# A change to a kernel

A Trainium2 kernel in raw Bass. Each change is traced through the code before it is run; then its result is given, and at the end why.

## The inputs

From the reference program:

~~~python
kernel_name = 'mk_flamingo_gated_d4_seqx_r8_3b4ec9'
~~~

The reference program's inputs, by name, type and shape:

~~~text
x: float32 [4, 512, 128]
ctx_1024: float32 [4, 77, 128]
mask_Bx1xSxS2_ff0: float32 [4, 1, 512, 77]
mask_1x1xSxS2_ik1: int32 [1, 1, 512, 77]
mask_Bx1x1xS2_fk0: float32 [4, 1, 1, 77]
g_xattn: float32 [4]
g_ffn: float32 [4]
L0_xattn_Wq: float32 [128, 128]
L0_xattn_bq: float32 [128]
L0_xattn_Wk: float32 [128, 128]
L0_xattn_bk: float32 [128]
L0_xattn_Wv: float32 [128, 128]
L0_xattn_bv: float32 [128]
L0_xattn_Wo: float32 [128, 128]
L0_xattn_bo: float32 [128]
L0_ffn_w_gate: float32 [352, 128]
L0_ffn_w_up: float32 [352, 128]
L0_ffn_w_down: float32 [128, 352]
L1_xattn_wo_w: float32 [128, 128]
L1_xattn_wo_b: float32 [128]
L1_ffn_router_w: float32 [8, 128]
L1_ffn_router_b: float32 [8]
L1_ffn_w1: float32 [8, 128, 512]
L1_ffn_b1: float32 [8, 512]
L1_ffn_w2: float32 [8, 512, 128]
L1_ffn_b2: float32 [8, 128]
L1_ffn_gamma: float32 [128]
L1_ffn_beta: float32 [128]
L2_xattn_Wq: float32 [8, 8]
L2_xattn_Wk: float32 [8, 8]
L2_xattn_Wv: float32 [8, 8]
L2_xattn_Wo: float32 [128, 128]
L2_xattn_bo: float32 [128]
L2_ffn_weight: float32 [128, 128]
L2_ffn_bias: float32 [128]
L3_xattn_WQ: float32 [128, 128]
L3_xattn_WK: float32 [128, 128]
L3_xattn_WV: float32 [128, 128]
L3_xattn_WO: float32 [128, 128]
L3_ffn_router_w: float32 [16, 128]
L3_ffn_bias: float32 [16]
L3_ffn_gate_w: float32 [16, 128, 128]
L3_ffn_up_w: float32 [16, 128, 128]
L3_ffn_down_w: float32 [16, 128, 128]
L3_ffn_sh_gate_w: float32 [128, 256]
L3_ffn_sh_up_w: float32 [128, 256]
L3_ffn_sh_down_w: float32 [256, 128]
~~~

## The kernel

This version passes the check below. Parts that the changes do not touch are left out, as marked.

~~~python
from contextlib import ExitStack
import numpy as np
import concourse.bass as bass
from concourse import mybir
F32 = mybir.dt.float32
F32R = mybir.dt.float32r
BF16 = mybir.dt.bfloat16
I32 = mybir.dt.int32
ALU = mybir.AluOpType
ACT = mybir.ActivationFunctionType
AX_X = mybir.AxisListType.X
B, S, D = 4, 512, 128
K = 77
H, DH = 16, 8
P = 128
TPB = S // P
T = B * TPB
L = 4
N = L * B
G = 4
HG = H // G
GK = HG * K
FI = 352
FQ = [(0, 128), (128, 128), (256, 96)]
F1 = 512
NE = 16
NG, EPG, TKG, TOPK = 4, 4, 2, 4
NX = NE + 2
CH = [(0, 110), (110, 88), (198, 110)]
RUNS = [(0, 0, 77, 0, 0), (1, 0, 33, 0, 77), (1, 33, 77, 1, 0), (2, 0, 44, 1, 44), (2, 44, 77, 2, 0), (3, 0, 77, 2, 33)]
NCH = 3 * G
VC = 18
NV = 4 * G
PAIRS = [(0, 0), (0, 1), (1, 1), (1, 2)]
ORDER = [(2 * f + i, j) for f in range(2) for i, j in ((0, 0), (0, 1), (1, 0), (1, 1), (0, 2), (1, 2))]
QUADS = [((0, 0, 0), (0, 1, 1), (1, 0, 0), (1, 1, 1)), ((0, 0, 1), (0, 1, 2), (1, 0, 1), (1, 1, 2))]
PTR = 8
def pos_of(g, j): return ORDER.index((g, j))
HEADS = (1, 2, 3)
def units_of(l, k, c):
    if l in HEADS and k == -1:
        return [(1, u) for u in range(3 * c - 24, min(3 * c - 21, 10))] if c >= 8 else []
    if k == -1 and c > 5:
        return [(1, u) for u in (range(2) if c == 6 else range(2 * c - 14, 2 * c - 12) if c > 7 else ())]
    first = 10 if k == 0 else 0
    return [(k + 1, u) for u in range(first + 3 * c, min(first + 3 * c + 3, 4 * TPB))] if 0 <= k + 1 < B else []
def quads_with(q): return 4 * (q // NCH) + 2 * (q % NCH // 6) + (1 if q % NCH % 6 in (0, 2) else 2)
KS = 98
SHARED = [NE, NE + 1]
STEPS = [(b, e) for b in (0, 1) for e in SHARED] + [(b, e) for b in (0, 1) for e in range(NE)] \
    + [(b, e) for b in (2, 3) for e in SHARED + list(range(NE))]
# ... lines 52 to 65 stand in the diff
def up_bank(n): return 2 + (n + 2) % 3
def sum_bank(b): return 5 + b % 2
EPS = 1e-5
EXP_BITS = 0x7F800000
RSQRT_GUESS = float(0x5F3759DF)
SCALE = [8.0 ** -0.5, 1.0, 128.0 ** -0.5, 8.0 ** -0.5]
R_BV, R_BO0, R_BO1, R_B2, R_GAM, R_BET, R_BO2, R_FB2 = range(8)
def program(nc, a, out):
    with ExitStack() as ctx:
        def sb(name, shape, dt=F32):
            return ctx.enter_context(nc.sbuf_tensor(name, shape, dt))
        def sem(name):
            return ctx.enter_context(nc.semaphore(name))
        ps = ctx.enter_context(nc.psum_tensor("ps", [P, 8, 512], F32))
        x = sb("x", [P, T, D])
        xn = sb("xn", [P, T, D])
        xnT = sb("xnT", [P, B, S])
        ident = sb("ident", [P, P])
        identb = sb("identb", [P, P], BF16)
        wp = sb("wp", [P, 11, P])
        cst = sb("cst", [P, 97])
        headsel, groupsel, pick = cst[:, 0:16], cst[:, 16:20], cst[:, 20:21]
        bq, bk, b1 = cst[:, 21:25], cst[:, 25:29], cst[:, 29:33]
        l2rep = cst[:, 33:57].rearrange("p (w e) -> p w e", w=3)
        gates, wr, rbias = cst[:, 57:65], cst[:, 65:81], cst[:, 81:97]
        l2w = sb("l2w", [P, 3, P])
        rows = sb("rows", [P, 8, D])
        tg = sb("tg", [P, 8])
        ctxT = sb("ctxT", [P, B * K])
        with ExitStack() as lent:
            kcH = lent.enter_context(nc.sbuf_tensor("kcH", [P, L, B * K], F32R))
            kcL = lent.enter_context(nc.sbuf_tensor("kcL", [P, L, B * K], F32R))
        dwH = sb("dwH", [P, NX, P], F32R)
        sb("gap0", [P, 160])
        with ExitStack() as lent:
            vs = lent.enter_context(nc.sbuf_tensor("vs", [K, N, D], F32))
            m2T = lent.enter_context(nc.sbuf_tensor("m2T", [P, S], BF16))
        with ExitStack() as lent:
            dwS = lent.enter_context(nc.sbuf_tensor("dwS", [P, NX, P], F32))
        dwL = sb("dwL", [P, NX, P], F32R)
        m3f = sb("m3f", [P, B, K])
        m3h = sb("m3h", [P, B, K], F32R)
        repb = sb("repb", [P, GK], BF16)
        yb = sb("yb", [P, TPB, D])
        st = sb("st", [P, T, 6])
        mv = sb("mv", [P, T, 2])
        var = sb("var", [P, T])
        nhv = sb("nhv", [P, T])
        nt = sb("nt", [P, T])
        rs = sb("rs", [P, T])
        rd = sb("rd", [P, T])
        nsh = sb("nsh", [P, T])
        kmH = sb("kmH", [P, 2, GK], F32R)
        kmL = sb("kmL", [P, 2, GK], F32R)
        hiT = sb("hiT", [P, 2, S], F32R)
        loT = sb("loT", [P, 2, S], F32R)
        mraw = sb("mraw", [P, 2, TPB, H])
        mhl = sb("mhl", [P, G, 2, HG, TPB])
        mT = sb("mT", [P, 2, P], F32R)
        o_sb = sb("o_sb", [P, 2, S])
        rden = sb("rden", [P, 2, 4 * TPB, 2])
        att = sb("att", [P, TPB, D])
        attT = sb("attT", [P, S])
        qw = sb("qw", [P, 2, S])
        qs = sb("qs", [P, 2, 44])
        qs2 = sb("qs2", [P, 2, 2, 32])
        hscale = sb("hscale", [P, 2, 44])
        am = sb("am", [P, 16])
        w8 = sb("w8", [P, P])
        w8b = sb("w8b", [P, P], BF16)
        w8T = sb("w8T", [P, P], BF16)
        x8b = sb("x8b", [P, TPB, D], BF16)
        x8T = sb("x8T", [P, 2, S], BF16)
        y8 = sb("y8", [P, TPB, D], BF16)
# ... lines 140 to 213 left out
        stats_ready, xn_ready, rstd_ready, xT_ps, xT_ready = [sem(n) for n in (
            "stats_ready", "xn_ready", "rstd_ready", "xT_ps", "xT_ready")]
# ... lines 216 to 242 left out
        LN_ORDER = [(n, b) for n in range(4) for b in range(B)] \
# ... lines 244 to 246 left out
        SHIFTED = [(n, b) for n in (1, 2) for b in range(B)] + LN_ORDER[4 * B:6 * B] + [(7, b) for b in range(B)]
        BY_POOL = [m for m in LN_ORDER if m not in OWN]
        def shift_count(m): return [k for k in SHIFTED if (k in OWN) == (m in OWN)].index(m) + 1
# ... lines 250 to 258 left out
            def link(ins):
                n[0] += 1
                ins.then_inc(chain, 1)
                eng.wait_ge(chain, n[0])
            return link
        T_LN = [0, 2, 3, 4, 6, 7]
        def nT(t, b): return 4 * T_LN.index(t) + b
# ... lines 266 to 272 left out
        def values_out(eng, l):
# ... lines 274 to 277 left out
            for h, k0, k1, j, r0 in RUNS:
                m, c = PAIRS.index((h // 2, j)), h % 2 * DH
# ... lines 280 to 296 left out
        def _(sp):
# ... lines 298 to 341 left out
                             x[:, b * TPB:(b + 1) * TPB, :]).then_inc(stored, 16)
            def next_mask(i):
                if i >= 1:
                    sp.wait_ge(m1_taken, i)
                if i == 0:
                    sp.dma_start(m1s[:, 0:GK], a["rep"]).then_inc(ld_m1, 16)
                elif i <= B:
                    sp.dma_start(m1s[0:K, :], a["m1T"][i - 1]).then_inc(ld_m1, 16)
                else:
                    sp.dma_start(m1s[0:K, :].bitcast(I32), a["m2T"]).then_inc(ld_m1, 16)
            sp.wait_ge(const_set, 3)
            next_mask(0)
            def key_constants(r, done):
                sp.dma_start(KG[96:P, r, :, :].rearrange("p g k -> p (g k)").bitcast(F32), kst).then_inc(done, 16)
            keys_out(0)
            sp.wait_ge(ld_neg, 16)
            key_constants(0, neg_first)
            keys_out(1)
            keys_in(0)
            queries_in(0)
            key_constants(1, neg_in)
            key_constants(2, neg_in)
            keys_in(1)
            queries_in(1)
            ffn0_weights()
            maxima_in(sp, 0, (0, 1))
            values_in(0)
            values_in(1)
            keys_out(2)
            keys_in(2)
            values_in(2)
            sp.dma_start(m3f[:, :, :], a["m3"].partition_broadcast(P)).then_inc(ld_const, 16)
            sp.dma_start(repb[:, :], a["repb"]).then_inc(ld_const, 16)
            sp.dma_start(w1s[:, :], a["w1"]).then_inc(ld_ffn1, 16)
            sp.dma_start(w2s[:, :, :], a["w2"].rearrange("(c p) d -> p c d", p=P)).then_inc(ld_ffn1, 16)
            sp.dma_start(w8[:, :], a["w8"]).then_inc(ld_ffn1, 16)
            for l in range(L):
                for k in range(-2, B):
                    if k + 2 < B and l * B + k + 2 >= 2:
                        queries_in(l * B + k + 2)
                    if l == 0 and k in (-1, 1, 3):
                        next_mask((k + 3) // 2)
                    if 0 <= k + 1 < B and l * B + k + 1 > 0:
                        maxima_in(sp, l * B + k + 1, range(G))
                    if l == 1 and k in (-1, 1):
                        next_mask(4 + (k + 1) // 2)
                    if l == 2 and k == -1:
                        sp.wait_ge(f1_ps, B)
                        sp.dma_start(mst[:, :, :], a["moe_gate"]).then_inc(ld_moe, 16)
                        sp.dma_start(low[:, :, :], a["low"].partition_broadcast(P)).then_inc(ld_moe, 16)
                    if l == 2 and k == 1:
                        sp.wait_ge(moe_lo, 1)
                        sp.dma_start(mst[:, :, :], a["moe_up"]).then_inc(ld_moe, 16)
                    if k >= 0 and l * B + k + 3 < N:
                        keys_out(l * B + k + 3)
                        keys_in(l * B + k + 3)
                    if k == 0 and l + 1 < L:
                        sp.dma_start(v_parts[l + 1], a["vn"].unsqueeze(1).to_broadcast([P, B, NV * VC])).then_inc(v_fill[l + 1], 16)
                    if k == 1 and l + 1 < L:
                        values_out(sp, l + 1)
                    if k >= 0 and l * B + k + 3 < N:
                        values_in(l * B + k + 3)
                    if l == 3 and k == 0:
                        sp.dma_start(dwS[:, :, :], a["moe_down"]).then_inc(ld_down, 16)
            def weights_in(b, e):
                k = b * NE + e
                if e == 0:
                    sp.wait_ge(cT_ready, b + 1)
                    sp.dma_start(c_parts[b].rearrange("e (t p) -> t e p", p=P), cT[:, b % 2, :]).then_inc(c_out[b], 16)
                    sp.wait_ge(c_out[b], 16)
                if k >= CRING:
                    sp.wait_ge(sc_done, k - CRING + 1)
                else:
                    sp.wait_ge(st_ps, NCH * N)
                sp.dma_start(cb[:, k % CRING, :], c_parts[b, e].partition_broadcast(P)).then_inc(cb_in[k % CRING], 16)
# ... lines 417 to 423 stand in the diff
        @block.gpsimd
        def _(pool):
            link = linker(pool, pool_chain)
            pool.memset(wst[:, 0:2, 2, :], 0.0).then_inc(const_set, 1)
            pool.memset(m1s[:, :], 0.0).then_inc(const_set, 1)
            pool.memset(PT[:, :, :], 0.0).then_inc(const_set, 1)
            pool.wait_ge(const_set, 3)
            pool.memset(QG[96:P, 2, :, :].bitcast(F32), 1.0).then_inc(const_set, 1)
            pool.wait_ge(const_set, 4)
            def key_rows(n):
                l, b = n // B, n % B
                pool.wait_ge(k_lo, l + 1)
                if n >= 2:
                    pool.wait_ge(k_out[n % 2], 32 * (n // 2))
                for dst, src in ((kmH, kcH), (kmL, kcL)):
                    last = pool.tensor_tensor(
                        dst[:, n % 2, :].rearrange("p (h k) -> p h k", k=K),
                        src[:, l, b * K:(b + 1) * K].bitcast(F32).unsqueeze(1).to_broadcast([P, HG, K]),
                        groupsel[:, :].unsqueeze(2).to_broadcast([P, HG, K]), ALU.mult)
                last.then_inc(km_ready, 1)
            def split_maxima(n):
                pool.wait_ge(max_done, 4 * TPB * (n + 1))
                if n >= 1:
                    pool.wait_ge(mT_ps, n)
                m = mraw[:, n % 2, :, :].rearrange("p i (g h) -> p g h i", h=HG)
                link(pool.tensor_copy(mhl[:, :, 0, :, :].bitcast(F32R), m))
                pool.tensor_tensor(mhl[:, :, 1, :, :].bitcast(F32R), m, mhl[:, :, 0, :, :], ALU.subtract).then_inc(m_split, 1)
            def mask_parts(i):
                pool.wait_ge(ld_m1, 16 * (i + 1))
                if i == 0:
                    pool.tensor_copy(rep[:, :], m1s[:, 0:GK]).then_inc(m1_taken, 1)
                elif i <= B:
                    hi, lo = m1_of(i - 1)
                    link(pool.tensor_copy(hi[:, (i - 1) % 2, :], m1s[:, :]))
                    pool.tensor_tensor(lo[:, (i - 1) % 2, :], m1s[:, :], hi[:, (i - 1) % 2, :].bitcast(F32), ALU.subtract).then_inc(m1_taken, 1)
                else:
                    pool.tensor_scalar(m2T[:, :], m1s[:, :].bitcast(I32), 0.0, -1e20, ALU.is_equal, ALU.mult).then_inc(m1_taken, 1)
            def last_masks():
                pool.wait_ge(ld_const, 48)
                link(pool.tensor_scalar(m3f[:, :, :], m3f[:, :, :], -1e9 / SCALE[3], None, ALU.mult))
                link(pool.tensor_copy(m3h[:, :, :], m3f[:, :, :]))
                link(pool.tensor_scalar(m3h[:, :, :], m3h[:, :, :].bitcast(F32), pick[:, 0:1], None, ALU.mult))
                pool.tensor_tensor(m3f[:, :, :], m3f[:, :, :], m3h[:, :, :].bitcast(F32), ALU.subtract).then_inc(m3_scaled, 1)
                pool.wait_ge(m3_scaled, 1)
            def mask_rows(n):
                pool.wait_ge(st_ps, NCH * (n - 2))
                pool.wait_ge(rstd_ready, ln_count[0])
                pool.wait_ge(m_split, n - 1)
                pool.tensor_copy(KG[96:98, n % 3, :, :].rearrange("p g (h k) -> p (g h) k", k=K),
                                 m3f[96:98, n % B, :].unsqueeze(1).to_broadcast([2, H, K])).then_inc(m3_rows, 1)
                pool.wait_ge(m3_rows, n - 3 * B + 1)
            def split_experts(hi, lo, n):
                pool.wait_ge(ld_moe, 16 * (2 + n))
                pool.tensor_copy(hi[:, :, :], mst[:, :, :]).then_inc(moe_split, 1)
                pool.wait_ge(moe_split, n + 1)
                pool.tensor_tensor(lo[:, :, :], mst[:, :, :], hi[:, :, :].bitcast(F32),
                                   ALU.subtract).then_inc(moe_lo, 1)
            def split_down(j):
                if j == 0:
                    pool.wait_ge(ld_down, 16)
                    pool.wait_ge(km_ready, N)
                s = slice(6 * j, 6 * j + 6)
                pool.tensor_copy(dwH[:, s, :], dwS[:, s, :]).then_inc(dw_hi, 1)
                pool.wait_ge(dw_hi, j + 1)
                pool.tensor_tensor(dwL[:, s, :], dwS[:, s, :], dwH[:, s, :].bitcast(F32), ALU.subtract).then_inc(dw_lo, 1)
            ln_count = [0]
            def refine(m, nb=1):
                b = m[1]
                s = slice(b * TPB, (b + nb) * TPB)
                v, t, y = nhv[:, s], nt[:, s], rs[:, s]
                ln_count[0] += nb
                pool.wait_ge(stats_ready, LN_ORDER.index(m) + nb)
                for step in range(3):
                    link(pool.tensor_tensor(t, v, y, ALU.mult))
                    link(pool.tensor_tensor(t, t, y, ALU.mult))
                    link(pool.tensor_scalar(t, t, 1.5, None, ALU.add))
                    ins = pool.tensor_tensor(y, y, t, ALU.mult)
# ... lines 501 to 506 stand in the diff
                pool.wait_ge(rstd_ready, BY_POOL.index(m) + 1)
                link(pool.tensor_tensor(nsh[:, s], mv[:, s, 0], rs[:, s], ALU.mult))
                pool.tensor_scalar(nsh[:, s], nsh[:, s], -1.0, None, ALU.mult).then_inc(nsh_ready, 1)
            def work_of(j):
                v, nb = job_of(j)
                w = [qw[:, i, 0:nb * 16].rearrange("p (b e) -> p b e", e=16) for i in range(2)]
                s = [qs2[:, j % 2, i, 0:nb].unsqueeze(2).to_broadcast([P, nb, 16]) for i in range(2)]
                return v, w, s
            def quantise_begun(j):
                v, w, s = work_of(j)
                pool.wait_ge(z_scales, j + 1)
                if j >= 1:
                    wait_job(pool, j - 1)
                pool.tensor_tensor(w[0], v, s[1], ALU.mult).then_inc(z_scaled, 1)
            def quantise_ended(j):
                v, w, s = work_of(j)
                pool.wait_ge(z_steps, j + 1)
                link(pool.tensor_tensor(w[0], w[0], w[1], ALU.add))
                link(pool.tensor_tensor(w[0], w[0], w[1], ALU.subtract))
                pool.tensor_tensor(v, w[0], s[0], ALU.mult).then_inc(wq_ready if j < 3 else xq_done, 1)
            def multiply(j):
                h = fh[:, j % 3, :, :].rearrange("p t (n e) -> p (t n) e", e=16)
                v = qh[:, j % 2, 0, :].rearrange("p (n e) -> p n e", e=16)
                pool.wait_ge(hq_scaled, j + 1)
                pool.tensor_tensor(h, v, hscale[:, j % 2, :].unsqueeze(2).to_broadcast([P, 44, 16]),
                                   ALU.mult).then_inc(hq_done, 1)
            pool.wait_ge(ld_const, 16)
            key_rows(0)
            for w in range(3):
                last = pool.tensor_tensor(
                    l2w[:, w, :].rearrange("p (h e) -> p h e", e=DH),
                    l2rep[:, w:w + 1, :].to_broadcast([P, H, DH]),
                    headsel[:, :].unsqueeze(2).to_broadcast([P, H, DH]), ALU.mult)
            last.then_inc(l2w_ready, 1)
            key_rows(1)
            refine((0, 2), 2)
            pool.wait_ge(ld_ident, 16)
            pool.tensor_copy(identb[:, :], ident[:, :]).then_inc(const_set, 1)
            key_rows(2)
            for l in range(L):
                for k in range(-2, B + 1):
                    n = l * B + k
                    if l == 0 and k == 1:
                        quantise_begun(2)
                        quantise_ended(2)
                    if 0 <= k < B and n + 2 < N and n + 2 >= 3 * B:
                        mask_rows(n + 2)
                    if 0 <= k < B and n + 3 < N:
                        key_rows(n + 3)
                    if 0 <= k + 1 < B:
                        split_maxima(n + 1)
                    if l == 0 and k == 0:
                        for j in range(2):
                            quantise_begun(j)
                            quantise_ended(j)
                    if l == 0 and k in (2, 3):
                        quantise_begun(k + 1)
                        quantise_ended(k + 1)
                    if l == 0 and k == B:
                        multiply(0)
                    if l == 2 and k == -1:
                        refine((5, B - 1))
                        shift((5, B - 1))
                    if l == 0 and k in (-1, 1, 3):
                        mask_parts((k + 1) // 2)
                    if l == 1 and k in (-1, 0, 2):
                        mask_parts((3, 4, 0, 5)[k + 1])
                    if l == 1 and k == 1:
                        last_masks()
                    if l == 2 and k == 0:
# ... lines 577 to 583 stand in the diff
                    if l == 3 and 1 <= k <= 3:
                        split_down(k - 1)
                if l == 0:
                    for j in range(1, T // 2):
                        multiply(j)
                if l == 1:
                    for m in LN_ORDER[4 * B:6 * B]:
                        if m not in OWN and m != (5, B - 1):
                            refine(m)
                            shift(m)
                if l == 3:
                    for n, (b, e) in enumerate(STEPS):
                        if e < NE:
                            k = b * NE + e
# ... lines 598 to 603 stand in the diff
            act.dma_start(cst[:, :], a["cst"]).then_inc(ld_const, 16)
            act.dma_start(ident[:, :], a["ident"]).then_inc(ld_ident, 16)
            def kv_out(l):
                act.wait_ge(kv_ps, 2 * l + 1)
                act.activation(kcH[:, l, :], ps[:, 4 + l % 2, 0:B * K], ACT.Identity,
                               bias=bk[:, l:l + 1]).then_inc(k_hi, 1)
                act.wait_ge(kv_ps, 2 * l + 2)
                dst = vs[:, l * B:(l + 1) * B, :]
                act.activation(dst, ps[0:K, 6 + l % 2, :].rearrange("p (b d) -> p b d", b=B), ACT.Identity).then_inc(v_evac, 1)
            act.wait_ge(ld_const, 16)
            act.activation(tg[:, :], gates, ACT.Tanh).then_inc(tg_ready, 1)
            kv_out(0)
            act.dma_start(rows[:, :, :], a["rows"].partition_broadcast(P)).then_inc(ld_rows, 16)
            act.dma_start(v_parts[0], a["vn"].unsqueeze(1).to_broadcast([P, B, NV * VC])).then_inc(v_fill[0], 16)
            kv_out(1)
            def xT_out(t, b):
                act.wait_ge(xT_ps, nT(t, b) + 1)
                act.activation(xnT[:, b, :], ps[:, 6, :], ACT.Identity).then_inc(xT_ready, 1)
            def normalise_out(m):
                act.wait_ge(shift_of(m), shift_count(m))
                for i in range(m[1] * TPB, (m[1] + 1) * TPB):
                    ins = act.activation(xn[:, i, :], x[:, i, :], ACT.Identity, bias=nsh[:, i:i + 1], scale=rs[:, i:i + 1])
                ins.then_inc(xn_ready, 1)
            def sums_out(n, h):
                act.wait_ge(pv_done, 4 * (4 * n + 2 * h + 2))
                if n >= 1:
                    act.wait_ge(oT_ps, 2 * (n - 1) + h + 1)
                act.activation(o_sb[0:114, h, :], ps[0:114, 6 + h, :], ACT.Copy).then_inc(o_out, 1)
            def attT_out(n):
                act.wait_ge(attT_ps, n + 1)
                act.activation(attT[:, :], ps[:, tail_bank(n, 1), :], ACT.Copy).then_inc(attT_ready, 1)
            def ffn_input_out(b, bank):
                act.wait_ge(xT_ps, nT(7, b) + 1)
                act.activation(xnT[:, b, :], ps[:, bank, :], ACT.Copy).then_inc(xT_ready, 1)
            def input_high(b):
                act.wait_ge(xT_ready, nT(7, b) + 1)
                if b < 2:
                    act.wait_ge(q_out[b], 16 * N)
                act.activation(in_of(b)[0], xnT[:, b, :], ACT.Copy).then_inc(hi3_ready, 1)
            def router_out(ts, bank):
                act.wait_ge(rt_ps, ts.stop // TPB)
                act.activation(sco[:, ts, :], ps[:, bank, 0:(ts.stop - ts.start) * NE].rearrange("p (t e) -> p t e", e=NE),
                               ACT.Exp, scale=-1.0).then_inc(rt_sig, ts.stop // TPB - ts.start // TPB)
            def attention(l):
                def xT_one(b):
                    act.wait_ge(xT_ps, nT(2 * l, b) + 1)
                    act.activation(xnT[:, b, :], ps[:, q_bank(l, b), :], ACT.Copy).then_inc(xT_ready, 1)
                def q_one(b):
                    n = l * B + b
                    act.wait_ge(q_ps, n + 1)
                    if n >= 2:
                        act.wait_ge(q_out[n % 2], 32 * (n // 2))
                    act.activation(hiT[:, n % 2, :], ps[:, q_bank(l, b), :], ACT.Identity, bias=bq[:, l:l + 1]).then_inc(q_hi, 1)
                def parts_out(b):
                    act.wait_ge(q_hi, b + 1)
                    act.dma_start(q_parts[b, 0], hiT[:, b, :].bitcast(F32)).then_inc(q_out[b], 16)
                    act.wait_ge(q_lo, b + 1)
                    act.dma_start(q_parts[b, 1], loT[:, b, :].bitcast(F32)).then_inc(q_out[b], 16)
                def maxima_out(b):
                    n = l * B + b
                    act.wait_ge(mT_ps, n + 1)
                    if n >= 2:
                        act.wait_ge(mg_in[(n - 2) % 3], 64 * uses(n - 2))
                    act.activation(mT[:, n % 2, :], ps[:, 2, 0:P], ACT.Copy).then_inc(mT_ready, 1)
                def weigh(b, c):
                    q = (l * B + b) * NCH + c
                    w = CH[ORDER[c][1]][1]
                    act.wait_ge(st_ps, q + 1)
                    if q >= PTR:
                        act.wait_ge(pv_done, 4 * quads_with(q - PTR))
                    act.activation(PT[0:w, q % PTR, :], ps[0:w, 4 + q % 2, :], ACT.Exp, scale=SCALE[l]).then_inc(exp_done, 1)
                if l == 3:
                    last = B - 1
                else:
# ... lines 678 to 692 left out
                for k in range(-1, last + 1):
                    for c in range(NCH):
# ... lines 695 to 721 left out
                        if l == 3 and k in (2, 3):
# ... lines 723 to 725 left out
                            if c == (11, 9)[k - 2]:
                                router_out(slice((k - 2) * TPB, (k - 1) * TPB), 2)
# ... lines 728 to 765 left out
            def ffn1(xT_one, q_one):
                def inner_out(b):
                    m = (4, b)
                    act.wait_ge(shift_of(m), shift_count(m))
                    for i in range(b * TPB, (b + 1) * TPB):
                        ins = act.activation(xn[:, i, :], xn[:, i, :], ACT.Identity, bias=nsh[:, i:i + 1], scale=rs[:, i:i + 1])
# ... lines 772 to 808 left out
            def ffn3():
# ... lines 810 to 819 left out
                def result_out(b):
                    act.wait_ge(f3_step, STEPS.index((b, NE - 1)) + 1)
# ... lines 822 to 825 left out
                for n in range(NS):
# ... lines 827 to 830 left out
                    if n in WEIGHTS_AT:
                        weights_out(WEIGHTS_AT[n])
                    if n >= 1:
                        hidden_high(n - 1)
                    if n == LATE_OUT:
                        attT_out(N - 1)
                    if n in INPUT_AT:
                        ffn_input_out(INPUT_AT[n], 7)
                        input_high(INPUT_AT[n])
                    if n == ROUTER_AT:
                        router_out(slice(2 * TPB, 4 * TPB), 7)
                    if n in RESULT_AT:
                        result_out(RESULT_AT[n])
# ... lines 844 to 849 left out
        def _(dve):
# ... lines 851 to 912 left out
            def statistics(src, b):
                tiles = range(b * TPB, (b + 1) * TPB)
                s = slice(b * TPB, (b + 1) * TPB)
# ... lines 916 to 921 left out
                dve.tensor_scalar(nhv[:, s], mv[:, s, 1], EPS, -0.5, ALU.add, ALU.mult)
                link(dve.tensor_scalar(var[:, s], mv[:, s, 1], EPS, None, ALU.add))
                dve.tensor_scalar(rs[:, s].bitcast(I32), var[:, s].bitcast(I32), -0.5, RSQRT_GUESS,
                                  ALU.mult, ALU.add).then_inc(stats_ready, 1)
            def refine_own(m):
                b = m[1]
                v, t, y = [w[:, b * TPB:(b + 1) * TPB] for w in (nhv, nt, rs)]
                dve.wait_ge(stats_ready, LN_ORDER.index(m) + 1)
                for step in range(3):
# ... lines 931 to 933 left out
                if m in SHIFTED:
                    s = slice(b * TPB, (b + 1) * TPB)
                    link(dve.tensor_tensor(nsh[:, s], mv[:, s, 0], rs[:, s], ALU.mult))
                    dve.tensor_scalar(nsh[:, s], nsh[:, s], -1.0, None, ALU.mult).then_inc(own_shift, 1)
            def apply(src, n, b):
                if (n, b) not in OWN:
                    dve.wait_ge(rstd_ready, BY_POOL.index((n, b)) + 1)
                for i in range(b * TPB, (b + 1) * TPB):
                    ins = dve.tensor_scalar(xn[:, i, :], src[:, i, :], mv[:, i, 0:1], rs[:, i:i + 1], ALU.subtract, ALU.mult)
# ... lines 943 to 984 left out
            def route(b, part):
                ts = slice(b * TPB, (b + 1) * TPB)
# ... lines 987 to 1043 left out
            def last_statistics(src, p):
                tiles = range((B - 1) * TPB, B * TPB)
                s = slice((B - 1) * TPB, B * TPB)
# ... lines 1047 to 1055 left out
                if p == 3:
                    dve.tensor_scalar(nhv[:, s], mv[:, s, 1], EPS, -0.5, ALU.add, ALU.mult)
                    link(dve.tensor_scalar(var[:, s], mv[:, s, 1], EPS, None, ALU.add))
                    dve.tensor_scalar(rs[:, s].bitcast(I32), var[:, s].bitcast(I32), -0.5, RSQRT_GUESS,
                                      ALU.mult, ALU.add).then_inc(stats_ready, 1)
            def last_root(m, p):
                s = slice((B - 1) * TPB, B * TPB)
                v, t, y = nhv[:, s], nt[:, s], rs[:, s]
                if p == 0:
                    dve.wait_ge(stats_ready, LN_ORDER.index(m) + 1)
# ... lines 1066 to 1069 left out
                if p == 3:
                    link(dve.tensor_tensor(nsh[:, s], mv[:, s, 0], rs[:, s], ALU.mult))
# ... lines 1072 to 1083 left out
            def last_of_ffn1(u):
                s = slice((B - 1) * TPB, B * TPB)
# ... lines 1086 to 1132 left out
            def attention(l):
# ... lines 1134 to 1165 left out
                def after(k, c):
# ... lines 1167 to 1172 left out
                    if k == 3 and l == 3:
                        if c == 0:
                            scores_out(slice(0, TPB))
# ... lines 1176 to 1266 left out
            def ffn1(q_rest, maximum):
                def inner_sum(b):
                    s = slice(b * TPB, (b + 1) * TPB)
# ... lines 1270 to 1277 left out
                def residual(b):
                    s = slice(b * TPB, (b + 1) * TPB)
# ... lines 1280 to 1332 left out
            def ffn3():
# ... lines 1334 to 1343 left out
                for n, (b, e) in enumerate(STEPS):
# ... lines 1345 to 1350 left out
                    if n == LATE_IN:
                        normalise(N - 1, 1)
                    if n == LATE_Y:
                        last_residual(B - 1)
                    if n == 1:
                        scores_out(slice(TPB, 2 * TPB))
# ... lines 1357 to 1360 left out
                    if n == LATE_X:
                        normalise_batch(7, 3)
                    if n - 1 in INPUT_AT:
                        input_low(INPUT_AT[n - 1])
                    if n == ROUTER_AT + 1:
                        scores_out(slice(2 * TPB, 4 * TPB))
                    if n in ROUTE_AT:
                        route(*ROUTE_AT[n])
                    if n in RESIDUAL_AT:
                        residual(RESIDUAL_AT[n])
# ... lines 1371 to 1386 left out
        def _(pe):
# ... lines 1388 to 1402 left out
            def xn_transposed(t, b):
                pe.wait_ge(y_done, B * (t // 2 + 1))
                pe.wait_ge(xn_ready, 4 * t + b + 1)
                if b >= 1:
                    pe.wait_ge(xT_ready, nT(t, b))
# ... lines 1408 to 1415 left out
            def router(b, bank):
                pe.wait_ge(xT_ready, nT(7, b) + 1)
# ... lines 1418 to 1451 left out
            def attention(l):
# ... lines 1453 to 1462 left out
                def queries(b):
                    pe.wait_ge(xT_ready, nT(2 * l, b) + 1)
                    pe.matmul(ps[:, q_bank(l, b), :], wq_of(l), xnT[:, b, :], start=True, stop=True).then_inc(q_ps, 1)
                def scores(b, i, g):
                    n = l * B + b
                    u = n * 4 * TPB + i * G + g
                    q = slice(i * P, (i + 1) * P)
# ... lines 1470 to 1510 left out
                def turned_scores(b, c):
# ... lines 1512 to 1518 left out
                    o, r = ps[0:w, 4 + q % 2, :], slice(r0, r0 + w)
# ... lines 1520 to 1527 left out
                def weighted_sums(b, f, s):
# ... lines 1529 to 1534 left out
                    for i, t, j in QUADS[s]:
                        g, p0 = 2 * f + i, 32 * (2 * i + t)
                        q = n * NCH + pos_of(g, j)
                        pe.matmul(ps[p0:p0 + VC, 6 + f, :], VN[:, n % 3, g * 4 + PAIRS.index((t, j)), :], PT[:, q % PTR, :],
# ... lines 1539 to 1621 left out
            def up(i):
                b, q = i // TPB, slice(i % TPB * P, (i % TPB + 1) * P)
# ... lines 1624 to 1674 left out
            def ffn1(turn_input, queries, scores):
# ... lines 1676 to 1686 left out
                for b in range(B):
                    pe.wait_ge(xT_ready, nT(3, b) + 1)
# ... lines 1689 to 1715 left out
                    if b >= 2:
                        pe.wait_ge(f2_read, b - 1)
                    for i in range(TPB):
                        ins = pe.matmul(ps[:, 6 + b % 2, i * D:(i + 1) * D], x8T[:, b % 2, i * P:(i + 1) * P], w8T[:, :], start=True, stop=True)
                    ins.then_inc(f2_ps, 1)
                    if b >= 2:
                        turn_input(b - 2)
                        queries(b - 2)
                for u in range(4 * TPB):
                    scores(0, u // G, u % G)
                    fill(2)
            def ffn3():
                def gate_up(n, b, e):
                    pe.wait_ge(xlo_done, b + 1)
                    hi, lo = in_of(b)
                    if n == 0:
                        pe.wait_ge(moe_lo, 2)
                        pe.wait_ge(max_done, 4 * TPB * N)
                        pe.wait_ge(exp_done, NCH * N - 1)
                    if n == 1:
                        pe.wait_ge(rt_sig, 2)
                    if n == 2:
                        pe.wait_ge(att_done, 2 * N - 1)
                    g, u = ps[:, n % 2, :], ps[:, up_bank(n), :]
                    if n >= 2:
                        pe.wait_ge(s3_done, n - 1)
                    pe.matmul(g, gH[:, e, :], hi, start=True, stop=False)
                    pe.matmul(g, gH[:, e, :], lo, start=False, stop=False)
                    pe.matmul(g, gL[:, e, :], hi, start=False, stop=True).then_inc(g3_ps, 1)
                    if n >= 3:
                        pe.wait_ge(h_lo, n - 2)
                    pe.matmul(u, uH[:, e, :], hi, start=True, stop=False)
                    pe.matmul(u, uH[:, e, :], lo, start=False, stop=False)
                    pe.matmul(u, uL[:, e, :], hi, start=False, stop=True).then_inc(u3_ps, 1)
                def down(n, b, e):
                    pe.wait_ge(h_hi, n + 1)
                    pe.wait_ge(h_lo, n + 1)
                    if n == 0:
                        pe.wait_ge(dw_lo, 3)
                        pe.wait_ge(exp_done, NCH * N)
                    if (b, e) == (1, NE):
                        pe.wait_ge(cT_ready, 1)
                    if b >= 2 and e == NE:
                        pe.wait_ge(y3_ready, b - 1)
                    o, r = ps[:, sum_bank(b), :], n % 3
                    pe.matmul(o, dwH[:, e, :], hH[:, r, :], start=e == NE, stop=False)
                    pe.matmul(o, dwL[:, e, :], hH[:, r, :], start=False, stop=False)
                    pe.matmul(o, dwH[:, e, :], hL[:, r, :], start=False, stop=e == NE - 1).then_inc(f3_step, 1)
                def turn_result(b):
                    pe.wait_ge(y3_ready, b + 1)
                    if b == 0:
                        pe.wait_ge(cT_ready, 2)
                    if b == 1:
                        pe.wait_ge(cT_ready, 3)
                    if b == 2:
                        pe.wait_ge(cT_ready, 4)
                    if b == 3:
                        pe.wait_ge(x_final, 3)
                    for i in range(TPB):
                        ins = pe.transpose(ps[:, 7, i * D:(i + 1) * D], y_sb[:, b % 2, i * P:(i + 1) * P], ident[:, :])
                    ins.then_inc(yT3_ps, 1)
                for n in range(NS + DLAG):
                    if n < NS:
                        gate_up(n, *STEPS[n])
                    if n == LATE_IN:
                        turn_sums(N - 1, 1)
                    if n == LATE_OUT:
                        att_transposed(N - 1)
                    if n == LATE_Y:
                        project(N - 1)
                    if n in INPUT_AT:
                        if INPUT_AT[n] == 2:
                            pe.wait_ge(y_done, N)
                        else:
                            pe.wait_ge(xT_ready, nT(7, 2) + 1)
                        ffn_input(INPUT_AT[n], 7)
                    if n == ROUTER_AT:
                        router(2, 7)
                        router(3, 7)
                    if n in WEIGHTS_AT:
                        if WEIGHTS_AT[n] == 1:
                            pe.wait_ge(rt_sig, 4)
                        if WEIGHTS_AT[n] == 2:
                            pe.wait_ge(x_final, 1)
                        if WEIGHTS_AT[n] == 3:
                            pe.wait_ge(x_final, 2)
# ... lines 1802 to 1809 stand in the diff
            ffn3()
def kernel(**inputs):
    import concourse.bacc as bacc
    from concourse.bass_utils import run_bass_kernel_spmd as run
    return launch(inputs, bacc, run)
def layout(i):
    f = np.float32
    i = {k: np.asarray(v) for k, v in i.items()}
    col = lambda v: v.reshape(-1, P).T
    zero = np.zeros(D, f)
    r = np.arange(P)
    owner = np.arange(GK) // K
    turned = np.arange(GK) % K
    kinit = np.zeros((32, G, GK), f)
    kinit[2:10] = -(np.arange(8)[:, None] % HG == owner).astype(f)[:, None, :]
    vn = np.zeros((P, NV, VC), f)
    for h, k0, k1, j, r0 in RUNS:
        for g in range(G):
            vn[r0:r0 + k1 - k0, g * 4 + PAIRS.index((h // 2, j)), 2 * DH + h % 2] = 1
    a = dict(
        x=i["x"],
        ident=np.eye(P, dtype=f),
        ctxT=i["ctx_1024"].reshape(B * K, D).T,
        wp=np.stack([i["L0_xattn_Wq"], i["L0_xattn_Wk"], i["L0_xattn_Wv"], i["L0_xattn_Wo"],
                     i["L1_xattn_wo_w"].T, i["L2_xattn_Wo"].T,
                     i["L3_xattn_WQ"], i["L3_xattn_WK"], i["L3_xattn_WV"], i["L3_xattn_WO"],
                     i["L3_xattn_WO"]], 1),
        rows=np.stack([i["L0_xattn_bv"], i["L0_xattn_bo"], i["L1_xattn_wo_b"], i["L1_ffn_b2"][0],
                       i["L1_ffn_gamma"], i["L1_ffn_beta"], i["L2_xattn_bo"], i["L2_ffn_bias"]]),
        kinit=kinit,
        cst=np.concatenate([(r[:, None] // DH == np.arange(H)).astype(f), (r[:, None] % 32 // DH == np.arange(HG)).astype(f),
                            (r[:, None] == 97).astype(f),
                            np.stack([i["L0_xattn_bq"], zero, zero, zero], 1), np.stack([i["L0_xattn_bk"], zero, zero, zero], 1),
                            col(i["L1_ffn_b1"][0]),
                            np.stack([np.tile(i["L2_xattn_" + n].T, (H, 1)) for n in ("Wq", "Wk", "Wv")], 1).reshape(P, 3 * DH),
                            np.tile(np.concatenate([i["g_xattn"], i["g_ffn"]]), (P, 1)),
                            i["L3_ffn_router_w"].T, np.tile(i["L3_ffn_bias"], (P, 1))], 1),
        rep=(r[:, None] == turned).astype(f),
        vn=vn.reshape(P, NV * VC),
        wgu=np.stack([i["L0_ffn_w_gate"], i["L0_ffn_w_up"]]),
        wd=i["L0_ffn_w_down"],
        m1T=i["mask_Bx1xSxS2_ff0"].reshape(B, S, K).transpose(0, 2, 1),
        m2T=i["mask_1x1xSxS2_ik1"].reshape(S, K).T,
        m3=i["mask_Bx1x1xS2_fk0"].reshape(B, K),
        w1=i["L1_ffn_w1"][0], w2=i["L1_ffn_w2"][0],
        w8=i["L2_ffn_weight"],
        moe_gate=np.concatenate([i["L3_ffn_gate_w"].transpose(1, 0, 2), i["L3_ffn_sh_gate_w"].reshape(D, 2, P)], 1),
        moe_up=np.concatenate([i["L3_ffn_up_w"].transpose(1, 0, 2), i["L3_ffn_sh_up_w"].reshape(D, 2, P)], 1),
        moe_down=np.concatenate([i["L3_ffn_down_w"].transpose(1, 0, 2), i["L3_ffn_sh_down_w"].reshape(2, P, D).transpose(1, 0, 2)], 1),
    )
    a = {k: np.ascontiguousarray(v) for k, v in a.items()}
    return a
def launch(inputs, bacc, run):
    nc = bacc.Bacc("TRN2", target_bir_lowering=False, num_devices=1)
    arrays = layout(inputs)
    aps = {k: nc.dram_tensor("in_" + k, v.shape, mybir.dt.from_np(v.dtype), kind="ExternalInput").ap()
           for k, v in arrays.items()}
    e = np.arange(NE)
    arrays["low"] = (e[None, :] < e[:, None]).astype(mybir.dt.np(BF16))
    arrays["repb"] = arrays["rep"].astype(mybir.dt.np(BF16))
    aps["repb"] = nc.dram_tensor("in_repb", (P, GK), BF16, kind="ExternalInput").ap()
    aps["low"] = nc.dram_tensor("in_low", (NE, NE), BF16, kind="ExternalInput").ap()
    out = nc.dram_tensor("out", (B, S, D), F32, kind="ExternalOutput").ap()
    program(nc, aps, out)
    r = run(nc, [{"in_" + k: v for k, v in arrays.items()}], core_ids=[0])
    return r.results[0]["out"]
~~~

## The check

Each version is built for the chip and then run in the instruction-level simulator with its race detector on. The run must end, and the outputs must be finite and agree with the reference within bounds. A version can fail by a data race, a semaphore race, a deadlock, NaN or inf, wrong values, a read of memory that it has not written, or a refusal by the build. The simulator fills memory that was never written with NaN and refuses most reads of bytes that still belong to an earlier tile.

## Change 1, to the kernel above

~~~diff
--- before.py
+++ after.py
@@ -52,14 +52,16 @@
 NS = len(STEPS)
 ROUTE_PARTS = 11
 CRING = 4
-WEIGHTS_AT = {0: 0, 15: 1, 31: 2, 50: 3}
+WEIGHTS_AT = {0: 0, 15: 1, 32: 2, 50: 3}
 RESULT_AT = {24: 0, 40: 1, 58: 2}
-RESIDUAL_AT = {26: 0, 42: 1, 60: 2}
+TURN_AT = {25: 0, 41: 1, 59: 2}
+RESIDUAL_AT = {27: 0, 43: 1, 61: 2}
 ROUTE_AT = {1 + p: (1, p) for p in range(ROUTE_PARTS)} | {15 + p + p // 2: (2, p) for p in range(ROUTE_PARTS)} \
     | {31 + p + p // 2: (3, p) for p in range(ROUTE_PARTS)}
-LATE_IN, LATE_OUT, LATE_Y, LATE_X = 0, 2, 3, 6
-INPUT_AT = {7: 2, 9: 3}
-ROUTER_AT = 12
+LATE_IN, LATE_OUT, LATE_Y, LATE_X = 0, 2, 3, 8
+INPUT_AT = {7: 2, 11: 3}
+ROUTER_AT = 13
+ROOT_AT = {4: 0, 5: 1, 6: 2}
 DLAG = 3
 def q_bank(l, b): return 5 if l == 1 and b < 2 else 2
 def h1_bank(c): return 3 + c % 2 * 4
@@ -417,7 +419,7 @@
             for b in range(B):
                 for e in range(NE):
                     weights_in(b, e)
-                    if b >= 1 and e == 8:
+                    if b >= 1 and e == 13:
                         store(b - 1)
             store(B - 1)
             sp.wait_ge(stored, 16 * B)
@@ -501,6 +503,19 @@
                     if step < 2:
                         link(ins)
                 ins.then_inc(rstd_ready, nb)
+            def refine_third(m, step):
+                s = slice(m[1] * TPB, (m[1] + 1) * TPB)
+                v, t, y = nhv[:, s], nt[:, s], rs[:, s]
+                if step == 0:
+                    pool.wait_ge(stats_ready, LN_ORDER.index(m) + 1)
+                link(pool.tensor_tensor(t, v, y, ALU.mult))
+                link(pool.tensor_tensor(t, t, y, ALU.mult))
+                link(pool.tensor_scalar(t, t, 1.5, None, ALU.add))
+                ins = pool.tensor_tensor(y, y, t, ALU.mult)
+                if step < 2:
+                    link(ins)
+                else:
+                    ins.then_inc(rstd_ready, 1)
             def shift(m):
                 b = m[1]
                 s = slice(b * TPB, (b + 1) * TPB)
@@ -577,7 +592,7 @@
                         split_experts(gH, gL, 0)
                     if l == 2 and k == 1:
                         split_experts(uH, uL, 1)
-                    if k >= 1:
+                    if k >= 1 and (l < 3 or k < B):
                         refine((2 * l + (l > 1) + 1, k - 1))
                         if l == 0:
                             shift((1, k - 1))
@@ -598,6 +613,8 @@
                             pool.wait_ge(s3_done, n + 1)
                             pool.wait_ge(cb_in[k % CRING], 16 * (k // CRING + 1))
                             pool.tensor_tensor(sg[:, n % 3, :], sg[:, n % 3, :], cb[:, k % CRING, :], ALU.mult).then_inc(sc_done, 1)
+                        if n in ROOT_AT:
+                            refine_third((8, B - 1), ROOT_AT[n])
         @block.scalar
         def _(act):
             link = linker(act, act_chain)
@@ -1802,8 +1819,8 @@
                         turn_weights(WEIGHTS_AT[n])
                     if n >= DLAG:
                         down(n - DLAG, *STEPS[n - DLAG])
-                    if n in RESULT_AT:
-                        turn_result(RESULT_AT[n])
+                    if n in TURN_AT:
+                        turn_result(TURN_AT[n])
                 turn_result(B - 1)
             for l in range(L):
                 attention(l)
~~~

### Trace

1. Hunks in order.
 - Constants: `WEIGHTS_AT` 31→32 for batch 2; new `TURN_AT` {25,41,59}; `RESIDUAL_AT` one later; `LATE_X` 6→8; `INPUT_AT` 9→11 for batch 3; `ROUTER_AT` 12→13; new `ROOT_AT` {4,5,6}. These touch bank 7, xT_ps, xT_ready, hi3_ready, xlo_done, rt_sig, cT_ready, yT3_ps, x_final.
 - SP: `store(b - 1)` moves from e == 8 to e == 13.
 - Pool: new `refine_third` on nhv, nt, rs of one batch, with stats_ready and rstd_ready.
 - Pool: `refine` is skipped for l == 3, k == B.
 - Pool: the expert loop calls `refine_third((8, B - 1), ROOT_AT[n])`.
 - PE: `turn_result` follows `TURN_AT`.

2. Step numbers. `STEPS` has 4 shared entries at n=0..3, then batch 0 experts at 4..19, batch 1 at 20..35, batch 2 shared at 36,37 and experts at 38..53, batch 3 shared at 54,55 and experts at 56..71. NS is 72.

3. Is the skipped refinement exactly replaced? At l=3, k=4 the argument was 2*3+1+1=8, so (8,3). `refine_third((8, B - 1), 0..2)` uses the same slice 12:16, the same stats count `LN_ORDER.index(m) + 1`, three Newton steps in order, and one final `ins.then_inc(rstd_ready, 1)`. rstd_ready therefore ends at the same total. The block at `if k >= 1` holds only this call and the l == 0 shift, so nothing else is lost.

4. Are the pool's own dependences kept? Steps 0 and 1 end in `link(ins)`, so rs is complete before the next third; within a third t is linked three times. The Trainium skill warns that consecutive Pool instructions are no barrier between cores; the explicit waits cover that. The sg multiplication in between touches sg and cb only. All operands are SBUF tensors, as GpSimd requires.

5. `ln_count[0]` is no longer raised for (8,3). Its reader is `mask_rows`, called only with n+2 < N, so at l=3 only for k=0,1. No reader follows the missing increment, and the count matches the real increments.

6. Can the moved root deadlock? At pool n=4 the multiplication (k=0) increments sc_done first, then waits stats_ready for (8,3). The DVE's residual of batch 3 is at `LATE_Y` = 3. Steps 0..3 are shared experts without a pool multiplication, so nothing before that point needs sc_done from step 4. The PE's path to it is turn_sums at 0, att_transposed at 2, project at 3; none needs the pool's root.

7. Consumer: `if n == LATE_X: normalise_batch(7, 3)`, now at DVE n=8. Does the DVE wait on something it must itself release afterwards? The last third comes after pool step 6, which needs s3_done 7 and cb_in for k=6. k=6 goes into slot 2 after `sc_done` 3, that is pool step 6's third predecessor at n=6 minus 4 = 2 in k, finished. s3_done's producing lines are left out; `gate_up` waits `s3_done, n - 1` for step n, so step 8's gate already needs 7. The DVE at n=8 is past steps 0..7 in its loop, so a count of 7 has its producers behind it. Had the call stayed at 6, the wait would have been for the last third of the same step, pool n=6; the new 8 leaves two steps.

8. Within DVE n=8, normalisation of batch 3 now precedes `input_low(INPUT_AT[7])`, batch 2. Does batch 2 feed the root? The root needs only stats, s3_done 7 and cb. `gate_up` first demands xlo_done 3 at n=36. No cycle.

9. PE n=11: `pe.wait_ge(xT_ready, nT(7, 2) + 1)` then ffn_input(3,7). Batch 2's evacuation of bank 7 by ACT at n=7 is that count, so bank 7 is free. ACT n=11 evacuates batch 3 and makes the high part; DVE n=12 makes the low part. xn for batch 3 comes from DVE n=8, before 11. The DVE at 8 needs nothing from PE 11.

10. Router. PE n=13 calls router(2,7) and router(3,7); `router` waits `xT_ready, nT(7, b) + 1`, so both the data and the evacuation of bank 7 by batch 3 are covered. ACT reads at 13 and raises rt_sig by 2. DVE `scores_out` is at 14, one ahead of route(2,0) at 15. PE's turn_weights(1) at 15 waits rt_sig 4, closing the bank 7 read.

11. Weights of batch 2. route(2,10) falls at 15+10+5=30, so PE 32 has its data. route(3,0) is at DVE 31, now ahead of the PE's turn by one step: could it overwrite the source or hang? The body of `route` is left out, and so are its waits. What can be checked is a hang if route(3,·) waits on cT_ready 3. PE 32 needs s3_done 31, h_lo 30 and `x_final` 1 (DVE 27), all from work at or before about step 30; ACT 32 needs PE 32. So even such a wait is released. Without a wait, PE 31 and DVE 31 were unordered before too, since both engines run freely; the printed lines show no new missing edge.

12. Expert weights for batch 2 are first needed at pool n=38. SP's `weights_in(2, 0)` waits cT_ready 3, from ACT 32. Batch 1's cb rows up to k=31 are already queued ahead, so the pool reaches step 35 meanwhile.

13. Bank 7 with turned results. PE 25 waits y3_ready 1 (ACT 24, after f3_step 20, issued at PE 22) and cT_ready 2 (weights at 15). DVE residual at 27 raises x_final; PE 32 waits `x_final, 1`. PE 41 waits cT_ready 3; residual at 43; PE 50 waits `x_final, 2`. PE 59 waits cT_ready 4; residual at 61; the last turn waits `x_final, 3`. The alternation result, weights, result stays closed by these waits. Is y_sb slot 0 safe at ACT 58? Turn 0 is at PE 25 and ACT 58 needs f3_step 54, raised by PE matmuls after it; matmuls complete in program order by the Trainium skill.

14. PE order at those steps: down(22) at 25, down(38) at 41, down(56) at 59 all precede the turn. down(36) at PE 39 needs y3_ready 1 and down(54) at PE 57 needs y3_ready 2 (ACT 40); neither depends on a later turn. RESULT_AT for ACT is unchanged.

15. Stores. SP at (1,13) has queued k=29, whose use is step 33, then waits for batch 0's final x, DVE 27. (2,13): k=45, step 51, against DVE 43. (3,13): k=61, step 69, against DVE 61. In each case the cb rows needed to reach the residual are already queued. `stored` still collects four increments of 16.

16. Forecast. No printed line loses an ordering edge or gains a cycle. The riskiest new access is the late write of rs by the pool against the DVE's normalisation at n=8; it is closed by the rstd_ready count `BY_POOL.index(...) + 1` as `apply` waits it, and its producer depends only on earlier steps. The main remainder is the left-out route body near steps 31 and 32. A pass is the likely result.

Verdict before the run: it passes the check (chance of passing: 88 in 100).

### Result

The version failed with a data race.

~~~text
PsumBankConflict: PSUM bank conflict (core 0): PE WRITE(ps) and the earlier Activation READ(ps) both use PSUM bank 7, partitions 0-31, and nothing orders them: the earlier instruction is Activation instruction #507 and engine PE is only synchronized with Activation instructions through #506.
Prior Instruction I-2924 : ACT Activation wait:S[xT_ps]>=24 out=[dt.float32@xnT_set+1536:[[2048, 128], [1, 512]]] in=[dt.float32@ps_set+3584:[[4096, 128], [1, 512]], 0, 1, 0] func=ActivationFunctionType.Copy  update:S[xT_ready]++1
Current Instruction I-9139 :  PE Matmult wait:S[xT_ready]>=23 out=[dt.float32@ps_set+3584:[[4096, 128], [1, 16]]] in=[dt.float32@cst_set+65:[[97, 128], [1, 16]], dt.float32@xnT_set+1024:[[2048, 128], [1, 128]]] start_tensor_calc=True stop_tensor_calc=True tile_size=(128, 128) tile_position=(0, 0) 
~~~

## Trying a fix

PE writes bank 7 in `router(2, 7)` after waiting only for `xT_ready` 23, while Activation #507 still reads batch 3's transpose there; that read raises the count to 24. Step 10 grants the first router call what only `router(3, 7)` waits for. Before the change, PE step 12 took `h_lo` 10; likely it follows `hidden_high(9)`, which ACT issues at step 10, after batch 3's read at step 9. With `INPUT_AT` 11 and `ROUTER_AT` 13, PE has `h_lo` 11, tied to `hidden_high(10)`, which ACT issues at step 11 before `ffn_input_out`. The two constants removed the accidental edge. A repair must order the first router write after count `nT(7, 3) + 1` = 24. A wait there keeps the new schedule. The other printed bank 7 handovers carry waits.

~~~diff
--- before.py
+++ after.py
@@ -1808,4 +1808,5 @@
                         ffn_input(INPUT_AT[n], 7)
                     if n == ROUTER_AT:
+                        pe.wait_ge(xT_ready, nT(7, 3) + 1)
                         router(2, 7)
                         router(3, 7)
~~~

PE cannot start either router product until `xT_ready` is 24, so Activation #507 has finished reading bank 7. The very next call, `router(3, 7)`, already waits for 24, and its transpose was issued at PE step 11, so no cycle is added. The remaining risk is a second fault hidden by this one, perhaps in the left-out `route` body or a later bank 7 handover; the printed waits there look complete. Chance of passing: 86 in 100.

The patched version passed the check.

The run confirms that the added wait for count 24 orders batch 3's read of bank 7 before the first router write; no second fault showed. It was not run on a chip. The patch cures the fault and keeps every schedule change. It gives up only a start of `router(2, 7)` ahead of that read. The old protection through `hidden_high(9)`, and the ordering inside `route`, rest on left-out lines.

## Why change 1 failed

The rule comes from the Trainium skill's PSUM page: two engines that touch one bank and quadrant need a semaphore between them, whatever columns they use. Before the change the protection was likely `gate_up`'s wait on h_lo, or its wait on s3_done; the producers of both are left out. A chip would be harmed if the accesses overlap: a collision error and bad reads. An earlier write would also replace batch 3's columns.

The trace in hindsight. Step 10 failed. It quoted `xT_ready, nT(7, b) + 1` and took it to cover "both the data and the evacuation of bank 7 by batch 3". That holds for b = 3 only. Writing out both counts would have shown it, as would asking what the gap lost when it shrank from three steps to two.

Step 16's "No printed line loses an ordering edge" falls with it, and its choice of riskiest access was wrong.

Step 7 also miscounted. Pool n=6 is expert 2 of batch 0, so k=2, not 6: it uses slot 2 at cb_in 16, and its load waits `st_ps, NCH * N`, not sc_done 3. Its conclusion about the root is unaffected.

To carry over. When a schedule change brings a bank's reader and its next writer closer together, put numbers on the wait of the first write after the read. A wait that the previous batch already met gives no order against this batch's read, and an implicit edge through the pipeline's lag may have been the only protection.
